# A change to a kernel

A Trainium2 kernel in Tile for eight cores. Each change is traced through the code before it is run; then its result is given, and at the end why.

## The inputs

From the reference program:

~~~python
kernel_name = 'mk_decoder_postln_d1_seqx_r8_5c6ec9'
~~~

The reference program's inputs, by name, type and shape, before any split over the cores:

~~~text
x: bfloat16 [16, 64, 256]
ctx_1024: bfloat16 [16, 64, 128]
L0_attn_Wq: bfloat16 [256, 256]
L0_attn_Wk: bfloat16 [256, 256]
L0_attn_Wv: bfloat16 [256, 256]
L0_attn_Wo: bfloat16 [256, 256]
L0_attn_Wbeta: bfloat16 [256, 16]
L0_attn_ln_w: bfloat16 [16, 16]
L0_attn_ln_b: bfloat16 [16, 16]
L0_attn_Wg1: bfloat16 [256, 16]
L0_attn_Wg2: bfloat16 [16, 256]
L0_attn_norm_w: bfloat16 [256]
L0_xattn_Wq: bfloat16 [256, 2048]
L0_xattn_Wk: bfloat16 [128, 2048]
L0_xattn_Wv: bfloat16 [128, 2048]
L0_xattn_Wo: bfloat16 [2048, 256]
L0_xattn_gq: bfloat16 [128]
L0_xattn_gk: bfloat16 [128]
L0_ffn_w_gate_up: bfloat16 [1408, 256]
L0_ffn_w_down: bfloat16 [256, 704]
~~~

## The kernel

This version passes the check below. Parts that the changes do not touch are left out, as marked.

~~~python
from contextlib import ExitStack, contextmanager
import numpy as np
import ml_dtypes
from concourse import mybir
import concourse.bass as bass
F32 = mybir.dt.float32
BF = mybir.dt.bfloat16
AF = mybir.ActivationFunctionType
OP = mybir.AluOpType
AX = mybir.AxisListType
ENG = mybir.EngineType
MAGIC = 12582912.0
# ... lines 13 to 20 left out
def bc(ap, shape):
    return ap.to_broadcast(shape)
def kernel(tc, ins, outs):
    nc = tc.nc
    V, S, G, T = nc.vector, nc.scalar, nc.gpsimd, nc.tensor
    out = outs[0]
    idx = np.arange(128)
    p16 = idx % 16
    same = (idx[:, None] // 16) == (idx[None, :] // 16)
    trim = np.ones((128, 64), np.float32)
    trim[:, 0:16] = p16[:, None] <= np.arange(16)[None, :]
    cen = (p16[:, None] == np.arange(16)[None, :]) - 1.0 / 16
    selg = np.zeros((128, 128), np.float32)
    selg[idx // 16, idx] = 1.0
    onec = np.zeros((128, 79), np.float32)
    onec[:, [15, 47]] = 1.0
    sel2 = (idx[:, None] % 32) == np.arange(16)[None, :]
    table = np.concatenate([np.eye(128), same, trim, cen, selg, onec, sel2], axis=1).astype(ml_dtypes.bfloat16)
    ctab = nc.inline_tensor(table, name="ctab")
    etab = nc.inline_tensor(np.eye(128).astype(np.float32), name="etab")
    with tc.tile_pool(name="w", bufs=1) as W, tc.tile_pool(name="ps", bufs=1, space=bass.MemoryType.PSUM) as P:
        def sb(shape, dt=F32, name=None):
            return W.tile(shape, dt, name=name)
        _n = [0]
        def ps(dt=F32, n=512, parts=128, tag="g"):
            _n[0] += 1
            return P.tile([parts, n], dt, name=f"{tag}{_n[0]}", tag=tag, bufs={"g": 4, "x": 2}[tag])
        kp = lambda nm: ins[nm][:, :].rearrange("(k p) n -> p k n", p=128)
        hb = lambda nm: ins[nm][:, :].rearrange("(h g) e -> (g e) h", h=2)
        x_sb = sb([128, 256], BF, "x_sb")
        nc.sync.dma_start(out=x_sb[:], in_=ins["x"][:, :, :].rearrange("b t f -> (b t) f"))
        ct = sb([128, 559], BF, "ct")
        nc.scalar.dma_start(out=ct[:], in_=ctab[:, :])
        ident, bdmask, trimask, cenm = ct[:, 0:128], ct[:, 128:256], ct[:, 256:320], ct[:, 320:336]
        selg, onec, sel2 = ct[0:8, 336:464], ct[:, 464:543], ct[0:64, 543:559]
        wk = sb([128, 2, 256], BF, "wk")
        nc.sync.dma_start(out=wk[:], in_=kp("L0_attn_Wk"))
        wbeta = sb([128, 2, 16], BF, "wbeta")
        nc.scalar.dma_start(out=wbeta[:], in_=kp("L0_attn_Wbeta"))
# ... lines 60 to 67 stand in the diff
        w2 = sb([32, 704], BF, "w2")
        nc.sync.dma_start(out=w2[:], in_=ins["L0_ffn_w_down"][:, :])
        wq = sb([128, 2, 256], BF, "wq")
# ... lines 71 to 76 stand in the diff
        nc.gpsimd.dma_start(out=wg2[:], in_=ins["L0_attn_Wg2"][:, :])
        ctx_sb = sb([128, 128], BF, "ctx_sb")
        nc.sync.dma_start(out=ctx_sb[:], in_=ins["ctx_1024"][:, :, :].rearrange("b t f -> (b t) f"))
        xwk = sb([128, 2048], BF, "xwk")
        nc.sync.dma_start(out=xwk[:], in_=ins["L0_xattn_Wk"][:, :])
        gq = sb([128, 1], BF, "gq")
        nc.gpsimd.dma_start(out=gq[:], in_=ins["L0_xattn_gq"][:].rearrange("(p o) -> p o", o=1))
        gk = sb([128, 1], BF, "gk")
        nc.gpsimd.dma_start(out=gk[:], in_=ins["L0_xattn_gk"][:].rearrange("(p o) -> p o", o=1))
        nw = sb([128, 2], BF, "nw")
        nc.gpsimd.dma_start(out=nw[:], in_=ins["L0_attn_norm_w"][:].rearrange("(j r) -> r j", j=2))
# ... lines 88 to 90 left out
        nc.sync.dma_start(out=xwv[:], in_=ins["L0_xattn_Wv"][:, :])
# ... lines 92 to 94 left out
        nc.sync.dma_start(out=xwo[:], in_=ins["L0_xattn_Wo"][:, :].rearrange("(h p) n -> p h n", p=128))
        eyef = sb([128, 128], F32, "eyef")
        nc.sync.dma_start(out=eyef[:], in_=etab[:, :])
        def const(val, nm, dt=F32):
            t = sb([128, 1], dt, nm)
            G.memset(t[:], val)
            return t
        eps6 = const(1e-6, "eps6")
        eps5 = const(1e-5, "eps5")
        ones = const(1.0, "ones", BF)
        nmag = const(-MAGIC, "nmag")
        nl128 = const(-float(np.log(128.0)), "nl128")
        ln2 = const(float(np.log(2.0)), "ln2")
        def rsqrt(outap, inap, scale, eps, tmp):
            S.activation(tmp, inap, AF.Ln, bias=eps, scale=scale)
            return S.activation(outap, tmp, AF.Exp, scale=-0.5)
        def sigmoid(outap, inap, clampt, bias=0.0):
            V.tensor_scalar(clampt, inap, -1.0, 40.0, OP.mult, OP.min)
            S.activation(clampt, clampt, AF.Exp)
            S.activation(clampt, clampt, AF.Ln, bias=1.0)
            return S.activation(outap, clampt, AF.Exp, scale=-1.0, bias=bias)
        H2 = lambda ap, fh: ap.rearrange("p (c f x) -> p c f x", c=4, f=2)[:, :, fh, :]
        C = lambda t, c: t[:, 64 * c:64 * c + 64]
        fe = lambda ap: ap.rearrange("p (f e) -> p f e", f=4)
        b16 = lambda ap: bc(ap.unsqueeze(2), [128, 4, 16])
        bd = lambda nm, cs: {c: sb([128, 4, 128], BF, f"{nm}{c}") for c in cs}
        t0b, keb, knb, vb = bd("t0b", range(4)), bd("keb", range(4)), bd("knb", (1, 2, 3)), bd("vb", range(4))
        v4 = [sb([128, 64], BF, f"v{c}") for c in range(4)]
        aq = [sb([128, 4, 4 - c, 16], BF, f"aq{c}") for c in range(4)]
        ch = {c: sb([128, 3, 64], F32, f"ch{c}") for c in (1, 2, 3)}
        akk = {(a, c): sb([128, 4, 128], BF, f"akk{a}{c}") for c in (1, 2, 3) for a in range(c)}
        M = {}
        def proj(p, off, lhs):
            for fh in range(2):
                for k in range(2):
                    T.matmul(H2(p[:, off:off + 256], fh), lhs(k, fh), xT[:, k, :], start=k == 0, stop=k == 1)
        def expand(eng, dst, src):
            return eng.tensor_tensor(out=dst[:].rearrange("p f (g d) -> p f g d", g=8),
                                     in0=bc(src.rearrange("p (f d) -> p f d", f=4).unsqueeze(2), [128, 4, 8, 16]),
# ... lines 134 to 156 stand in the diff
            pav = pa[:, 0:64 * n].rearrange("p (f x) -> p f x", f=4)
            for f in range(4):
                T.matmul(pav[:, f, :], keb[c][:, f, :], qTn[:].rearrange("p (c f t) -> p c f t", c=4, f=4)[:, c:4, f, :], start=True, stop=True)
            return lambda: V.tensor_tensor(out=aq[c][:].rearrange("p f c t -> p f (c t)"), in0=pav,
                                           in1=bc(trimask[:, 0:16 * n].unsqueeze(1), [128, 4, 16 * n]), op=OP.mult)
        def mm_o(c):
            for f in range(4):
                fs = slice(16 * f, 16 * f + 16)
                if c < 3:
# ... lines 166 to 175 stand in the diff
            V.tensor_reduce(out=s1[:], in_=fe(pb[:, 0, :]), op=OP.add, axis=AX.X)
            lt = sb([128, 4], F32, f"lt{c}")
            rR = sb([128, 2, 4], F32, f"rR{c}")
            S.activation(lt[:], s1[:], AF.Ln, bias=eps6[:], scale=1.0 / 16)
            S.activation(rR[:, 1, :], lt[:], AF.Exp, scale=-1.0)
            M["s", c] = S.activation(rR[:, 0, :], lt[:], AF.Exp, scale=-0.5)
            act()
            V.tensor_tensor(out=pb[:, 3, :], in0=pb[:, 0, :], in1=ch[c][:, 0, :], op=OP.mult)
            s3 = sb([128, 3, 4], F32, f"s3{c}")
            V.tensor_reduce(out=s3[:].rearrange("p k f -> p (k f)"), in_=pb[:, 1:4, :].rearrange("p k (f e) -> p (k f) e", f=4),
                            op=OP.add, axis=AX.X)
            V.scalar_tensor_tensor(out=fe(ch[c][:, 2, :]), in0=b16(s3[:, 0, :]), scalar=-1.0 / 16, in1=fe(pb[:, 1, :]), op0=OP.mult, op1=OP.add)
            hide()
            wt = sb([128, 2, 4], F32, f"wt{c}")
            wz = sb([128, 4], F32, f"wz{c}")
            pz = sb([128, 2, 64], F32, f"pz{c}")
            V.scalar_tensor_tensor(out=wt[:], in0=s3[:, 1:3, :], scalar=1.0 / 16, in1=rR[:], op0=OP.mult, op1=OP.mult)
            V.tensor_tensor(out=pz[:].rearrange("p k (f e) -> p k f e", f=4), in0=ch[c][:, 1:3, :].rearrange("p k (f e) -> p k f e", f=4),
                            in1=bc(rR[:].unsqueeze(3), [128, 2, 4, 16]), op=OP.mult)
# ... lines 195 to 201 stand in the diff
        tr = sb([128, 4, 256], F32, "tr")
        ogT = sb([128, 2, 2, 4, 16], BF, "ogT")
        def post(lo, hi):
            n = hi - lo
            cs = slice(64 * lo, 64 * hi)
            pQf = (pQ if lo == 0 else pQ3)[:, 0:n, :].rearrange("p c x -> p (c x)")
            ov = lambda t: t.rearrange("p (c f t) -> p c f t", c=n, f=4)
            S.activation(sqb[:, 0, cs], pQf, AF.Square)
            pr = ps()
            T.matmul(pr[:, 0:64 * n], bdmask, sqb[:, 0, cs], start=True, stop=True)
            yield
            V.tensor_tensor(out=og[:, cs], in0=pQf, in1=wsig[:, cs], op=OP.mult)
            yield
            rsqrt(tr[:, 1, cs], pr[:, 0:64 * n], 1.0 / 16, eps6[:], tr[:, 0, cs])
            yield
            V.tensor_tensor(out=og[:, cs], in0=og[:, cs], in1=tr[:, 1, cs], op=OP.mult)
            V.tensor_tensor(out=og[:, cs], in0=og[:, cs], in1=qbs[:, cs], op=OP.add)
            yield
            S.activation(sqb[:, 1, cs], og[:, cs], AF.Square)
            pr = ps()
            T.matmul(pr[:, 0:64 * n], bdmask, sqb[:, 1, cs], start=True, stop=True)
            yield
            rsqrt(tr[:, 3, cs], pr[:, 0:64 * n], 1.0 / 16, eps6[:], tr[:, 2, cs])
            yield
            V.tensor_tensor(out=ogT[:, :, :, lo:hi, :].rearrange("p f b c t -> p c (f b) t"), in0=ov(og[:, cs]), in1=ov(tr[:, 3, cs]), op=OP.mult)
            yield
        cT = sb([128, 128], BF, "cT")
        gqk = sb([128, 1], F32, "gqk")
        kTr = sb([128, 16, 128], BF, "kTr")
        xsq = sb([128, 16, 128], BF, "xsq")
        kTx = sb([128, 16, 128], BF, "kTx")
        vN = sb([128, 2, 8, 128], BF, "vN")
        hs = lambda t, g: t[:, 4 * g:4 * g + 4, :].rearrange("p h x -> p (h x)")
        def mm_k(g):
            pk = ps(tag="x")
            for i in range(4):
                h = 4 * g + i
# ... lines 239 to 245 stand in the diff
        def mm_kb(g):
            pk = ps(tag="x")
            for i in range(4):
                T.matmul(pk[:, 128 * i:128 * i + 128], bc(sel2[:, 4 * g + i:4 * g + i + 1], [64, 128]), xrh[:], start=True, stop=True)
# ... lines 250 to 256 stand in the diff
            return lambda: S.copy(vN[:, b, 4 * q:4 * q + 4, :].rearrange("p h d -> p (h d)"), pv[:])
        am1, am2 = sb([88, 2], F32, "am1"), sb([32, 1], F32, "am2")
        sc1, sc2 = sb([88, 2], F32, "sc1"), sb([32, 1], F32, "sc2")
        iv1, iv2 = sb([88, 2], F32, "iv1"), sb([32, 1], F32, "iv2")
        qq1, qq2 = sb([88, 2, 256], F32, "qq1"), sb([32, 704], F32, "qq2")
        w1q, w2q = sb([88, 2, 256], BF, "w1q"), sb([32, 704], BF, "w2q")
        pay = sb([128, 550], BF, "pay")
# ... lines 264 to 267 left out
        xc = sb([128, 256], F32, "xc")
        xst = sb([128, 6], F32, "xst")
        xmv = sb([128, 2], F32, "xmv")
        with tc.manual_schedule(engines={ENG.PE, ENG.Activation, ENG.DVE, ENG.Pool}):
            xT = sb([128, 2, 128], BF, "xT")
            pt = ps(BF, 1024)
            pt2 = ps(BF, 1024)
            for k, (p, cp) in enumerate(((pt, V.tensor_copy), (pt2, S.copy))):
                T.transpose(p[:, 0:128], x_sb[:, 128 * k:128 * k + 128], ident)
                cp(xT[:, k, :].rearrange("p (c b t) -> p b c t", c=4, b=2), p[:, 0:128].rearrange("p (b c t) -> p b c t", b=2, c=4))
            wbr = sb([128, 2, 256], BF, "wbr")
            V.tensor_copy(wbr[:].rearrange("p k (h e) -> p (k h) e", e=16), bc(wbeta[:].rearrange("p k h -> p (k h)").unsqueeze(2), [128, 32, 16]))
            pK, pV, pQB = ps(), ps(), ps()
            proj(pK, 0, lambda k, fh: wk[:, k, 128 * fh:128 * fh + 128])
            proj(pQB, 256, lambda k, fh: wbr[:, k, 128 * fh:128 * fh + 128])
            ksq = sb([128, 256], BF, "ksq")
            S.activation(ksq[:], pK[:, 0:256], AF.Square)
            V.tensor_reduce(out=am1[:], in_=w1[:], op=OP.max, axis=AX.X, apply_absolute_value=True)
            beta = sb([128, 256], F32, "beta")
            clamp(beta[:], pQB[:, 256:512])
            pks = ps(tag="x")
            T.matmul(pks[:, 0:256], bdmask, ksq[:], start=True, stop=True)
            pw2n = ps(tag="x")
            T.matmul(pw2n[:, 0:32], selg, lnn[:].rearrange("p h e -> p (h e)"), start=True, stop=True)
            proj(pQB, 0, lambda k, fh: wq[:, k, 128 * fh:128 * fh + 128])
            proj(pV, 0, lambda k, fh: wv[:, k, 128 * fh:128 * fh + 128])
            pg1 = ps(tag="x")
            for k in range(2):
                T.matmul(pg1[0:16, 0:128], wg1[:, k, :], xT[:, k, :], start=k == 0, stop=k == 1)
# ... lines 297 to 323 stand in the diff
            cenw = sb([128, 2, 2, 16], BF, "cenw")
            lbd = sb([128, 2, 128], BF, "lbd")
            for fh in range(2):
                G.tensor_scalar(cenf[:, fh, :], cenm, lnf[:, 0, fh:fh + 1], 0.0, OP.mult, OP.add)
# ... lines 328 to 482 stand in the diff
            tq = sb([128, 16], F32, "tq")
            rq = sb([128, 16], F32, "rq")
            def mm_xq(g):
                pq = ps()
                for i in range(4):
# ... lines 488 to 496 stand in the diff
            pT = sb([128, 8, 128], BF, "pT")
            oT = sb([128, 16, 128], BF, "oT")
            sm = sb([128, 16, 64], F32, "sm")
            ex = sb([128, 16, 64], F32, "ex")
            mx = sb([128, 16], F32, "mx")
            nb = sb([128, 16], F32, "nb")
            den = sb([128, 16], F32, "den")
# ... lines 504 to 506 left out
            def mm_s(g):
                psx[g] = ps()
                for i in range(4):
                    h = 4 * g + i
                    for b in range(2):
                        T.matmul(psx[g][64 * b:64 * b + 64, 64 * i:64 * i + 64], qTx[:, h, 64 * b:64 * b + 64], kTx[:, h, 64 * b:64 * b + 64], start=True, stop=True)
            sv = lambda g: psx[g][:, 0:256].rearrange("p (h x) -> p h x", h=4)
            def s_max(g):
                V.tensor_reduce(out=H4(mx, g), in_=sv(g), op=OP.max, axis=AX.X)
            def s_sub(g):
# ... lines 517 to 522 stand in the diff
            def s_prob(g, eng):
                V.reciprocal(H4(rden, g), H4(den, g))
                eng.tensor_tensor(out=H4(prob, g), in0=H4(ex, g), in1=bc(H4(rden, g).unsqueeze(2), [128, 4, 64]), op=OP.mult)
            def s_fused(h):
                S.activation(ex[:, h, :], psx[h // 4][:, 64 * (h % 4):64 * (h % 4) + 64], AF.Exp, scale=rq[:, h:h + 1], bias=nb[:, h:h + 1], accum_out=den[:, h:h + 1])
            def mm_p(g):
                pp = ps(BF, 1024, tag="x")
                for i in range(2):
                    T.transpose(pp[:, 128 * i:128 * i + 128], prob[:, 4 * g + 2 * i:4 * g + 2 * i + 2, :].rearrange("p h x -> p (h x)"), ident)
                S.copy(pT[:, 2 * g:2 * g + 2, :].rearrange("p h x -> p (h x)"), pp[:, 0:256])
            def mm_ov(g):
                po2 = [ps(tag="x"), ps(tag="x")]
                for i in range(4):
                    h = 4 * g + i
                    hp, par = h // 2, 64 * (h % 2)
# ... lines 538 to 567 stand in the diff
            G.tensor_tensor(out=wf[:], in0=xwo[:, :, 0:128], in1=xwo[:, :, 128:256], op=OP.add)
# ... lines 569 to 601 stand in the diff
                    T.transpose(pw[:, 176 * k + 88 * i:176 * k + 88 * i + 88], w1q[:, i, 128 * k:128 * k + 128], ident[0:88, 0:88])
            pw2 = ps(BF, 1024)
# ... lines 604 to 636 stand in the diff
            V.tensor_copy(mu2[:], pO[:, 256:257])
            V.scalar_tensor_tensor(out=y2[:], in0=pO[:, 0:256], scalar=mu2[:], in1=x1[:], op0=OP.subtract, op1=OP.add)
        def sumsq_ln(y, nm):
            junk = sb([128, 256], BF, nm + "j")
            s = sb([128, 1], F32, nm + "s")
            S.activation(junk[:], y, AF.Square, accum_out=s[:])
            l = sb([128, 1], F32, nm + "l")
            S.activation(l[:], s[:], AF.Ln, bias=eps5[:], scale=1.0 / 256)
            rr = sb([128, 1], F32, nm + "r")
            S.activation(rr[:], l[:], AF.Exp, scale=-0.5)
            return l, rr
        with tc.collective(replica_groups=[list(range(8))], shared_outs=[wall[:]], sems=1) as cc:
            (recv,) = cc.sems
            cc.remote_dma_broadcast_einops(wall[:], pay[:], remote_sem=recv, repeat="R p f -> S p R f")
            cc.wait_inc(recv, 16, acquire=[wall[:]])
        wms = sb([128, 6], F32, "wms")
        V.tensor_reduce(out=wms[:], in_=wall[:, :, 544:550].rearrange("p r i -> p i r"), op=OP.add, axis=AX.X)
# ... lines 654 to 657 left out
        V.tensor_reduce(out=ax[:], in_=y2[:], op=OP.max, axis=AX.X, apply_absolute_value=True)
# ... lines 659 to 661 left out
        V.reciprocal(ia[:], axc[:])
        ix = sb([128, 1], F32, "ix")
        V.scalar_tensor_tensor(out=ix[:], in0=r2[:], scalar=1e8, in1=ia[:], op0=OP.mult, op1=OP.min)
        xr = sb([128, 256], F32, "xr")
        V.tensor_scalar(xr[:], y2[:], ix[:], MAGIC, OP.mult, OP.add)
        sx = sb([128, 1], F32, "sx")
        V.tensor_tensor(out=sx[:], in0=axc[:], in1=r2[:], op=OP.mult)
        V.tensor_scalar(sx[:], sx[:], 1e-8, None, OP.max)
        x2 = sb([128, 256], F32, "x2")
        G.tensor_scalar(x2[:], y2[:], r2[:], 0.0, OP.mult, OP.add)
        px = ps()
        for k in range(2):
            T.transpose(px[:, 128 * k:128 * k + 128], xr[:, 128 * k:128 * k + 128], eyef[:])
        xqT = sb([128, 2, 128], BF, "xqT")
        V.tensor_scalar(xqT[:].rearrange("p k x -> p (k x)"), px[:, 0:256], MAGIC, None, OP.subtract)
        gp, up = [], []
        for t in range(2):
            for lst, base in ((gp, 0), (up, 4)):
                p = ps()
                for k in range(2):
                    T.matmul(p[:, 0:352], xqT[:, k, :], wall[:, base + 2 * t:base + 2 * t + 2, 176 * k:176 * k + 176], start=k == 0, stop=k == 1)
# ... lines 683 to 686 left out
        for t in range(2):
            sl = slice(352 * t, 352 * t + 352)
            sil = S.activation(ee[:, sl], gp[t][:, 0:352], AF.Silu, scale=sx[:])
            V.tensor_tensor(out=hh[:, sl], in0=ee[:, sl], in1=up[t][:, 0:352], op=OP.mult)
            V.tensor_reduce(out=ah2[:, t:t + 1], in_=hh[:, sl], op=OP.max, axis=AX.X, apply_absolute_value=True)
        with tc.issue_after(sil.ins):
            S.preload_act_table_set("natural_log_exp_and_others")
        ah = sb([128, 1], F32, "ah")
        V.tensor_tensor(out=ah[:], in0=ah2[:, 0:1], in1=ah2[:, 1:2], op=OP.max)
# ... lines 696 to 699 left out
        V.reciprocal(ih[:], sh[:])
        V.tensor_tensor(out=ih[:], in0=ih[:], in1=sx[:], op=OP.mult)
        hT = sb([128, 6, 128], BF, "hT")
        pd = ps()
        for t in range(2):
            n3 = 384 if t == 0 else 320
            V.tensor_scalar(hh[:, 384 * t:384 * t + n3], hh[:, 384 * t:384 * t + n3], ih[:], MAGIC, OP.mult, OP.add)
            ph = ps()
            for i in range(3):
                ii = 3 * t + i
                n = 128 if ii < 5 else 64
                T.transpose(ph[0:n, 128 * i:128 * i + 128], hh[:, 128 * ii:128 * ii + n], eyef[:])
            if t == 0:
                S.activation(hT[:, 0:3, :].rearrange("p k x -> p (k x)"), ph[:, 0:384], AF.Identity, bias=nmag[:])
            else:
                V.tensor_scalar(hT[:, 3:5, :].rearrange("p k x -> p (k x)"), ph[:, 0:256], MAGIC, None, OP.subtract)
                V.tensor_scalar(hT[0:64, 5, :], ph[0:64, 256:384], MAGIC, None, OP.subtract)
        for i in range(6):
            n = 128 if i < 5 else 64
            T.matmul(pd[:, 0:256], hT[0:n, i, :], wall[0:n, :, 352 + 32 * i:384 + 32 * i], start=i == 0, stop=i == 5, skip_group_check=True)
        for i in range(6):
            n = 128 if i < 5 else 64
            T.matmul(pd[:, 256:257], hT[0:n, i, :], wmb[0:n, i:i + 1], start=False, stop=i == 5, skip_group_check=True)
        y3 = sb([128, 256], F32, "y3")
        V.scalar_tensor_tensor(out=y3[:], in0=pd[:, 0:256], scalar=sh[:], in1=x2[:], op0=OP.mult, op1=OP.add)
        m3 = sb([128, 1], F32, "m3")
        nm3 = sb([128, 1], F32, "nm3")
        V.tensor_tensor(out=m3[:], in0=pd[:, 256:257], in1=sh[:], op=OP.mult)
# ... lines 728 to 730 left out
        S.activation(jk[:], y3[:], AF.Square, bias=nm3[:], accum_out=s3s[:])
        l3 = sb([128, 1], F32, "l3")
        r3 = sb([128, 1], F32, "r3")
        rsqrt(r3[:], s3s[:], 1.0 / 256, eps5[:], l3[:])
# ... lines 735 to 742 left out
~~~

## The check

Each version is built for the chip and then run in the instruction-level simulator with its race detector on. The run must end, and the outputs must be finite and agree with the reference within bounds. A version can fail by a data race, a semaphore race, a deadlock, NaN or inf, wrong values, a read of memory that it has not written, or a refusal by the build. The simulator fills memory that was never written with NaN and refuses most reads of bytes that still belong to an earlier tile. Tile gives a tile its slot at its first write; tiles of one tag take their slots in the order in which the code first writes them, while other ready work may be reordered; a deadlock over slots is found when the kernel is built.

## Change 1, to the kernel above

~~~diff
--- before.py
+++ after.py
@@ -60,8 +60,6 @@
         lnt = sb([128, 2, 2], BF, "lnt")
         nc.gpsimd.dma_start(out=lnt[:, 0, :], in_=hb("L0_attn_ln_w"))
         nc.gpsimd.dma_start(out=lnt[:, 1, :], in_=hb("L0_attn_ln_b"))
-        lnn = sb([8, 2, 16], BF, "lnn")
-        nc.scalar.dma_start(out=lnn[:], in_=ins["L0_attn_ln_w"][:, :].rearrange("(h g) e -> g h e", h=2))
         S.preload_act_table_set("natural_log_exp_and_others")
         w1 = sb([88, 2, 256], BF, "w1")
         nc.sync.dma_start(out=w1[:], in_=ins["L0_ffn_w_gate_up"][:, :].rearrange("(i p) n -> p i n", p=88))
@@ -71,6 +69,8 @@
         nc.sync.dma_start(out=wq[:], in_=kp("L0_attn_Wq"))
         wv = sb([128, 2, 256], BF, "wv")
         nc.sync.dma_start(out=wv[:], in_=kp("L0_attn_Wv"))
+        lnn = sb([8, 2, 16], BF, "lnn")
+        nc.gpsimd.dma_start(out=lnn[:], in_=ins["L0_attn_ln_w"][:, :].rearrange("(h g) e -> g h e", h=2))
         wg1 = sb([128, 2, 16], BF, "wg1")
         nc.gpsimd.dma_start(out=wg1[:], in_=kp("L0_attn_Wg1"))
         wg2 = sb([16, 256], BF, "wg2")
@@ -134,23 +134,30 @@
                                      in1=bc(bdmask.rearrange("p (g d) -> p g d", g=8).unsqueeze(1), [128, 4, 8, 16]), op=OP.mult)
         def clamp(outap, inap):
             V.tensor_scalar(outap, inap, -1.0, 40.0, OP.mult, OP.min)
-        def mm_c(c):
+        def mm_cb(c):
             p = P.tile([128, 64], F32, name="pC0", tag="kh", bufs=1) if c == 0 else ps()
             for f in range(4):
-                for n, (l, e) in enumerate(((t0b[c][:, f, :], 0), (t0b[c][:, f, :], 1), (lbd[:, f // 2, :], 0), (lbd[:, f // 2, :], 1))):
-                    T.matmul(p[:, 16 * f:16 * f + 16], l, cenw[:, f // 2, e, :], start=n == 0, stop=n == 3)
+                for e in range(2):
+                    T.matmul(p[:, 16 * f:16 * f + 16], lbd[:, f // 2, :], cenw[:, f // 2, e, :], start=f == 0 and e == 0, stop=False, skip_group_check=True)
+            return p
+        def mm_ct(c, p):
+            for f in range(4):
+                for e in range(2):
+                    T.matmul(p[:, 16 * f:16 * f + 16], t0b[c][:, f, :], cenw[:, f // 2, e, :], start=False, stop=e == 1, skip_group_check=True)
             return p
         def mm_a(c1, c):
             pa = ps()
             for f in range(4):
                 T.matmul(pa[:, 128 * f:128 * f + 128], keb[c1][:, f, :], knb[c][:, f, :], start=True, stop=True)
             return lambda: S.copy(akk[c1, c][:].rearrange("p f x -> p (f x)"), pa[:])
-        def mm_kh(c):
-            kh = P.tile([128, 64], F32, name=f"kh{c}", tag="kh", bufs=1)
-            M["kh", c] = kh
-            for f in range(4):
-                for c1 in range(c):
-                    M["t", c] = T.matmul(kh[:, 16 * f:16 * f + 16], akk[c1, c][:, f, :], v4[c1][:, 16 * f:16 * f + 16], start=c1 == 0, stop=c1 == c - 1)
+        def mm_kh(c, c1):
+            if c1 == 0:
+                M["kh", c] = (P.tile([128, 64], F32, name=f"kh{c}", tag="kh", bufs=1),
+                              ps() if c == 3 else P.tile([128, 64], F32, name=f"khd{c}", tag="q", bufs=1))
+            for p in M["kh", c]:
+                for f in range(4):
+                    T.matmul(p[:, 16 * f:16 * f + 16], akk[c1, c][:, f, :], v4[c1][:, 16 * f:16 * f + 16],
+                             start=c1 == 0 and f == 0, stop=c1 == c - 1, skip_group_check=True)
         def mm_q(c):
             n = 4 - c
             pa = ps()
@@ -166,10 +173,11 @@
                     T.matmul(pQ[:, c:3, fs], vb[c][:, f, :], aq[c][:, f, 0:3 - c, :], start=(c == 0 and f == 0), stop=True, skip_group_check=True)
                 T.matmul(pQ3[:, 0, fs], vb[c][:, f, :], aq[c][:, f, 3 - c, :], start=(c == 0 and f == 0), stop=True, skip_group_check=True)
         def chain(c, hide, act, pre=None):
-            kh = M["kh", c]
+            kha, kh = M["kh", c]
+            kh = kh[:, 0:64]
             pb = sb([128, 4, 64], F32, f"pb{c}")
-            S.activation(pb[:, 0, :], kh[:], AF.Square)
-            V.tensor_tensor(out=pb[:, 1:3, :], in0=bc(kh[:].unsqueeze(1), [128, 2, 64]), in1=ch[c][:, 0:2, :], op=OP.mult)
+            S.activation(pb[:, 0, :], kha[:], AF.Square)
+            V.tensor_tensor(out=pb[:, 1:3, :], in0=bc(kh.unsqueeze(1), [128, 2, 64]), in1=ch[c][:, 0:2, :], op=OP.mult)
             if pre:
                 pre()
             s1 = sb([128, 4], F32, f"s1{c}")
@@ -195,7 +203,7 @@
             V.tensor_tensor(out=wz[:], in0=wt[:, 0, :], in1=wt[:, 1, :], op=OP.add)
             V.tensor_tensor(out=pz[:, 0, :], in0=pz[:, 0, :], in1=pz[:, 1, :], op=OP.add)
             V.tensor_tensor(out=wz[:], in0=wz[:], in1=rR[:, 1, :], op=OP.mult)
-            V.tensor_tensor(out=fe(pz[:, 1, :]), in0=fe(kh[:]), in1=b16(wz[:]), op=OP.mult)
+            V.tensor_tensor(out=fe(pz[:, 1, :]), in0=fe(kh), in1=b16(wz[:]), op=OP.mult)
             M["v", c] = V.tensor_tensor(out=v4[c][:], in0=pz[:, 0, :], in1=pz[:, 1, :], op=OP.subtract)
         og = sb([128, 256], F32, "og")
         sqb = sb([128, 2, 256], BF, "sqb")
@@ -239,7 +247,7 @@
                 T.matmul(pk[:, 128 * i:128 * i + 128], xwk[:, 128 * h:128 * h + 128], cT[:], start=True, stop=True)
             return lambda: S.copy(hs(kTr, g), pk[:])
         def k_sq(g):
-            V.tensor_tensor(out=hs(xsq, g), in0=hs(kTr, g), in1=hs(kTr, g), op=OP.mult)
+            G.tensor_tensor(out=hs(xsq, g), in0=hs(kTr, g), in1=hs(kTr, g), op=OP.mult)
         def mm_ks(g):
             for h in range(4 * g, 4 * g + 4):
                 T.matmul(pks2[0:64, 0:128], onec[:, 15 - h:79 - h], xsq[:, h, :], start=h == 0, stop=h == 15)
@@ -250,7 +258,7 @@
             return lambda: V.scalar_tensor_tensor(out=hs(kTx, g), in0=hs(kTr, g), scalar=gqk[:], in1=pk[:], op0=OP.mult, op1=OP.mult)
         def mm_v(n):
             b, q = n // 2, n % 2
-            pv = ps(tag="x")
+            pv = ps()
             xv = xwv[:].rearrange("p (q h i d) -> p q i h d", q=2, h=4, i=2)
             for i in range(2):
                 T.matmul(pv[64 * i:64 * i + 64, :], cT[:, 64 * b:64 * b + 64], xv[:, q, i, :, :], start=True, stop=True)
@@ -297,27 +305,23 @@
             V.tensor_reduce(out=am2[:], in_=w2[:], op=OP.max, axis=AX.X, apply_absolute_value=True)
             ktl = sb([128, 256], F32, "ktl")
             rk = sb([128, 256], F32, "rk")
-            for c in (1, 2, 3):
-                S.activation(ch[c][:, 0, :].rearrange("p (h b e) -> p h b e", h=2, b=2),
-                             bc(pw2n[:, 0:32].rearrange("p (h e) -> p h e", h=2).unsqueeze(2), [128, 2, 2, 16]), AF.Square)
             S.activation(ktl[:], pks[:, 0:256], AF.Ln, bias=eps6[:])
             S.activation(beta[:], beta[:], AF.Exp)
             S.activation(rk[:], ktl[:], AF.Exp, scale=-0.5)
             S.activation(beta[:], beta[:], AF.Ln, bias=1.0)
             sq = sb([128, 256], F32, "sq")
-            clamp(sq[:], pQB[:, 0:256])
             g1T = sb([16, 128], BF, "g1T")
             S.copy(g1T[:], pg1[0:16, 0:128])
             S.activation(beta[:], beta[:], AF.Exp, scale=-1.0, bias=ln2[:])
-            S.activation(sq[:], sq[:], AF.Exp)
             pg = ps(tag="x")
             for fh in range(2):
                 T.matmul(H2(pg[:, 0:256], fh), wg2[:, 128 * fh:128 * fh + 128], g1T[:], start=True, stop=True)
             pc = ps(BF, 1024, tag="x")
             T.transpose(pc[:, 0:128], ctx_sb[:], ident)
-            S.activation(sq[:], sq[:], AF.Ln, bias=1.0)
             S.copy(cT[:], pc[:, 0:128])
-            S.activation(sq[:], sq[:], AF.Exp, scale=-1.0)
+            for c in (1, 2, 3):
+                S.activation(ch[c][:, 0, :].rearrange("p (h b e) -> p h b e", h=2, b=2),
+                             bc(pw2n[:, 0:32].rearrange("p (h e) -> p h e", h=2).unsqueeze(2), [128, 2, 2, 16]), AF.Square)
             lnf = sb([128, 2, 2], F32, "lnf")
             G.tensor_copy(lnf[:], lnt[:])
             cenf = sb([128, 2, 16], F32, "cenf")
@@ -328,155 +332,169 @@
                 G.tensor_scalar(lbd[:, fh, :], bdmask, lnf[:, 1, fh:fh + 1], 0.0, OP.mult, OP.add)
             G.tensor_copy(cenw[:, :, 0, :], cenf[:])
             G.tensor_tensor(out=cenw[:, :, 1, :], in0=cenf[:], in1=cenw[:, :, 0, :], op=OP.subtract)
+            kTn = sb([128, 256], BF, "kTn")
+            V.tensor_tensor(out=kTn[:], in0=pK[:, 0:256], in1=rk[:], op=OP.mult)
+            clamp(sq[:], pQB[:, 0:256])
+            expand(V, knb[1], C(kTn, 1))
+            expand(G, knb[2], C(kTn, 2))
             lbB = sb([128, 256], F32, "lbB")
             for fh in range(2):
                 G.tensor_copy(H2(lbB[:], fh), bc(lnf[:, 1, fh:fh + 1].unsqueeze(2), [128, 4, 32]))
-            kTn = sb([128, 256], BF, "kTn")
-            V.tensor_tensor(out=kTn[:], in0=pK[:, 0:256], in1=rk[:], op=OP.mult)
-            expand(V, knb[1], C(kTn, 1))
-            expand(G, knb[2], C(kTn, 2))
             kTe = sb([128, 256], BF, "kTe")
             V.scalar_tensor_tensor(out=kTe[:], in0=kTn[:], scalar=-1.0, in1=beta[:], op0=OP.mult, op1=OP.mult)
-            expand(V, keb[0], C(kTe, 0))
-            a01 = mm_a(0, 1)
-            a01()
             t0 = sb([128, 256], BF, "t0")
             V.tensor_tensor(out=t0[:], in0=kTn[:], in1=pV[:, 0:256], op=OP.subtract)
+            expand(V, keb[0], C(kTe, 0))
+            S.activation(sq[:], sq[:], AF.Exp)
+            S.activation(sq[:], sq[:], AF.Ln, bias=1.0)
+            k0 = mm_k(0)
+            pC0 = mm_cb(0)
+            a01 = mm_a(0, 1)
+            k0()
+            k_sq(0)
+            a01()
             expand(V, t0b[0], C(t0, 0))
             expand(G, t0b[2], C(t0, 2))
-            pQ = P.tile([128, 4, 64], F32, name="pQ", tag="q", bufs=1)
-            pC0 = mm_c(0)
+            mm_ct(0, pC0)
             expand(V, t0b[1], C(t0, 1))
             V.tensor_scalar(v4[0][:], pC0[:, 0:64], float(1e-6 ** -0.5), None, OP.mult)
-            mm_kh(1)
-            pC1 = mm_c(1)
+            pC1 = mm_ct(1, mm_cb(1))
             S.copy(ch[1][:, 1, :], pC1[:, 0:64])
+            mm_kh(1, 0)
+            S.activation(sq[:], sq[:], AF.Exp, scale=-1.0)
             expand(V, keb[1], C(kTe, 1))
             expand(G, keb[2], C(kTe, 2))
             expand(G, knb[3], C(kTn, 3))
-            a12, a02 = mm_a(1, 2), mm_a(0, 2)
-            k0 = mm_k(0)
+            a02, a12 = mm_a(0, 2), mm_a(1, 2)
             sig = sb([128, 256], F32, "sig")
             qTn = sb([128, 256], BF, "qTn")
+            pC2 = mm_cb(2)
             def act1():
                 a02()
                 a12()
-                pC2 = mm_c(2)
-                S.activation(sig[:], sig[:], AF.Exp)
+                mm_ct(2, pC2)
                 S.copy(ch[2][:, 1, :], pC2[:, 0:64])
-            def hide1():
-                V.tensor_tensor(out=qTn[:], in0=sq[:], in1=pQB[:, 0:256], op=OP.mult)
-            chain(1, hide1, act1, lambda: clamp(sig[:], pg[:, 0:256]))
-            k0()
+            chain(1, lambda: None, act1)
             expand(G, vb[0], v4[0][:])
             expand(G, t0b[3], C(t0, 3))
+            mm_kh(2, 0)
+            mm_kh(2, 1)
+            V.tensor_tensor(out=qTn[:], in0=sq[:], in1=pQB[:, 0:256], op=OP.mult)
+            clamp(sig[:], pg[:, 0:256])
+            k1 = mm_k(1)
             q0 = mm_q(0)
-            mm_kh(2)
-            q0()
-            q1 = mm_q(1)
             a03, a13, a23 = mm_a(0, 3), mm_a(1, 3), mm_a(2, 3)
-            k1 = mm_k(1)
+            pC3 = mm_cb(3)
             def act2():
                 a03()
                 a13()
                 a23()
-                pC3 = mm_c(3)
-                S.activation(sig[:], sig[:], AF.Ln, bias=1.0)
+                mm_ct(3, pC3)
                 S.copy(ch[3][:, 1, :], pC3[:, 0:64])
-                S.activation(sig[:], sig[:], AF.Exp, scale=-1.0)
-            chain(2, q1, act2)
+                S.activation(sig[:], sig[:], AF.Exp)
+            chain(2, lambda: None, act2)
+            k_sq(1)
             expand(G, vb[1], v4[1][:])
             expand(G, keb[3], C(kTe, 3))
-            mm_kh(3)
-            q2 = mm_q(2)
+            mm_kh(3, 0)
+            mm_kh(3, 1)
+            mm_kh(3, 2)
+            q0()
+            expand(V, vb[2], v4[2][:])
+            q1 = mm_q(1)
+            pQ = P.tile([128, 4, 64], F32, name="pQ", tag="q", bufs=1)
             pQ3 = ps()[:, 0:64].unsqueeze(1)
             wsig = sb([128, 256], F32, "wsig")
             qbs = sb([128, 256], F32, "qbs")
             G.tensor_tensor(out=qbs[:], in0=qTn[:], in1=lbB[:], op=OP.add)
+            g0 = post(0, 3)
+            def act3():
+                S.activation(sig[:], sig[:], AF.Ln, bias=1.0)
+                S.activation(sig[:], sig[:], AF.Exp, scale=-1.0)
+                k1()
+            chain(3, q1, act3)
+            k2 = mm_k(2)
+            q2 = mm_q(2)
             for fh in range(2):
                 G.tensor_scalar(H2(wsig[:], fh), H2(sig[:], fh), lnf[:, 0, fh:fh + 1], 0.0, OP.mult, OP.add)
             G.tensor_tensor(out=qbs[:], in0=qbs[:], in1=sig[:], op=OP.mult)
-            expand(V, vb[2], v4[2][:])
             q2()
-            q3 = mm_q(3)
             mm_o(0)
             mm_o(1)
             mm_o(2)
-            g0 = post(0, 3)
-            def act3():
-                k1()
-                next(g0)
-            chain(3, q3, act3)
             expand(V, vb[3], v4[3][:])
+            q3 = mm_q(3)
+            q3()
             mm_o(3)
             next(g0)
+            k2()
+            next(g0)
+            next(g0)
             g3 = post(3, 4)
-            next(g0)
-            k2 = mm_k(2)
-            k2()
-            next(g3)
-            next(g0)
-            V.tensor_scalar(sc1[:], am1[:], 1.0 / 127.0, 1e-8, OP.mult, OP.max)
-            V.tensor_scalar(sc2[:], am2[:], 1.0 / 127.0, 1e-8, OP.mult, OP.max)
-            V.reciprocal(iv1[:], sc1[:])
-            V.reciprocal(iv2[:], sc2[:])
             next(g3)
             next(g0)
             next(g3)
-            k_sq(0)
-            next(g0)
-            next(g3)
-            k3 = mm_k(3)
             next(g3)
             next(g0)
-            next(g3)
-            k3()
             G.tensor_copy(nwf[:], nw[:])
             for j in range(2):
                 G.tensor_scalar(wop[:, j, 0:256], woa[:, j, :], nwf[:, j:j + 1], 0.0, OP.mult, OP.add)
+            next(g3)
+            next(g3)
+            next(g0)
             V.tensor_reduce(out=wsum[:], in_=wop[:, :, 0:256], op=OP.add, axis=AX.X)
+            next(g3)
+            next(g0)
             V.tensor_scalar(wop[:, :, 256], wsum[:], 1.0 / 256, None, OP.mult)
             next(g3)
+            k3 = mm_k(3)
+            k3()
             py = ps()
             for j in range(2):
                 T.matmul(py[:, 0:257], ogT[:, j, :, :, :].rearrange("p b c t -> p (b c t)"), wop[:, j, :], start=j == 0, stop=j == 1)
-            for i in range(2):
-                G.tensor_scalar(qq1[:, i, :], w1[:, i, :], iv1[:, i:i + 1], MAGIC, OP.mult, OP.add)
-                G.tensor_scalar(w1q[:, i, :], qq1[:, i, :], MAGIC, sc1[:, i:i + 1], OP.subtract, OP.mult)
-            G.tensor_scalar(qq2[:], w2[:], iv2[:], MAGIC, OP.mult, OP.add)
-            G.tensor_scalar(w2q[:], qq2[:], MAGIC, sc2[:], OP.subtract, OP.mult)
-            G.memset(pay[64:128, 512:544], 0.0)
             V.bn_stats(out=xst[:], in_=x_sb[:])
-            k_sq(1)
+            k_sq(2)
+            k_sq(3)
+            G.tensor_tensor(out=gqk[:], in0=gq[:], in1=gk[:], op=OP.mult)
+            G.tensor_scalar(gqk[:], gqk[:], float(1.0 / np.sqrt(128.0)), 0.0, OP.mult, OP.add)
+            V.tensor_scalar(sc1[:], am1[:], 1.0 / 127.0, 1e-8, OP.mult, OP.max)
             V.bn_aggr(out=xmv[:], in_=xst[:])
+            V.tensor_scalar(sc2[:], am2[:], 1.0 / 127.0, 1e-8, OP.mult, OP.max)
             V.tensor_scalar(xc[:], x_sb[:], xmv[:, 0:1], None, OP.subtract)
+            pks2 = P.tile([64, 128], F32, name="pks2", tag="kh", bufs=1)
+            for g in range(3):
+                mm_ks(g)
             y1b = sb([128, 256], BF, "y1b")
             y1 = sb([128, 256], F32, "y1")
             mu1 = sb([128, 1], F32, "mu1")
+            vv0, vv1 = mm_v(0), mm_v(1)
+            vv0()
             V.tensor_copy(mu1[:], py[:, 256:257])
-            k_sq(2)
+            V.reciprocal(iv1[:], sc1[:])
+            V.reciprocal(iv2[:], sc2[:])
             V.scalar_tensor_tensor(out=y1b[:], in0=py[:, 0:256], scalar=mu1[:], in1=xc[:], op0=OP.subtract, op1=OP.add)
-            pks2 = P.tile([64, 128], F32, name="pks2", tag="kh", bufs=1)
-            for g in range(3):
-                mm_ks(g)
+            vv1()
+            mm_ks(3)
             x1T = sb([128, 2, 128], BF, "x1T")
             p1 = ps(BF, 1024)
             for k in range(2):
                 T.transpose(p1[:, 128 * k:128 * k + 128], y1b[:, 128 * k:128 * k + 128], ident)
-            S.copy(x1T[:].rearrange("p k x -> p (k x)"), p1[:, 0:256])
-            k_sq(3)
-            V.scalar_tensor_tensor(out=y1[:], in0=py[:, 0:256], scalar=mu1[:], in1=xc[:], op0=OP.subtract, op1=OP.add)
-            mm_ks(3)
             xtl = sb([64, 128], F32, "xtl")
             xrr = sb([64, 128], F32, "xrr")
             xrh = sb([64, 128], BF, "xrh")
             rsqrt(xrr[:], pks2[:], 1.0 / 128, eps5[0:64, :], xtl[:])
+            S.copy(x1T[:].rearrange("p k x -> p (k x)"), p1[:, 0:256])
+            V.scalar_tensor_tensor(out=y1[:], in0=py[:, 0:256], scalar=mu1[:], in1=xc[:], op0=OP.subtract, op1=OP.add)
             V.tensor_copy(xrh[:], xrr[:])
             V.tensor_tensor(out=xrh[32:64, :], in0=xrr[32:64, :], in1=xrh[32:64, :], op=OP.subtract)
             n1j, n1s, l1, r1 = sb([128, 256], BF, "n1j"), sb([128, 1], F32, "n1s"), sb([128, 1], F32, "l1"), sb([128, 1], F32, "r1")
             R1d, hl1, x1 = sb([128, 1], F32, "R1d"), sb([128, 1], F32, "hl1"), sb([128, 256], F32, "x1")
-            G.tensor_tensor(out=gqk[:], in0=gq[:], in1=gk[:], op=OP.mult)
-            G.tensor_scalar(gqk[:], gqk[:], float(1.0 / np.sqrt(128.0)), 0.0, OP.mult, OP.add)
+            for i in range(2):
+                G.tensor_scalar(qq1[:, i, :], w1[:, i, :], iv1[:, i:i + 1], MAGIC, OP.mult, OP.add)
+                G.tensor_scalar(w1q[:, i, :], qq1[:, i, :], -MAGIC, sc1[:, i:i + 1], OP.add, OP.mult)
+            G.tensor_scalar(qq2[:], w2[:], iv2[:], MAGIC, OP.mult, OP.add)
+            G.tensor_scalar(w2q[:], qq2[:], -MAGIC, sc2[:], OP.add, OP.mult)
+            G.memset(pay[64:128, 512:544], 0.0)
             qTx = sb([128, 16, 128], BF, "qTx")
             sqT = sb([128, 16, 128], BF, "sqT")
             pss = P.tile([128, 16], F32, name="pss", tag="q", bufs=1)
@@ -488,9 +506,10 @@
                     h = 4 * g + i
                     for k in range(2):
                         T.matmul(pq[:, 128 * i:128 * i + 128], xwq[:, k, 128 * h:128 * h + 128], x1T[:, k, :], start=k == 0, stop=k == 1)
-                S.copy(hs(qTx, g), pq[:])
+                return lambda: S.copy(hs(qTx, g), pq[:])
             def q_sq(g):
                 V.tensor_tensor(out=hs(sqT, g), in0=hs(qTx, g), in1=hs(qTx, g), op=OP.mult)
+            def mm_pss(g):
                 for h in range(4 * g, 4 * g + 4):
                     T.matmul(pss[:, h:h + 1], sqT[:, h, :], ones[:], start=True, stop=True)
             prob = sb([128, 16, 64], BF, "prob")
@@ -517,6 +536,7 @@
                 V.tensor_tensor(out=H4(sm, g), in0=sv(g), in1=bc(H4(mx, g).unsqueeze(2), [128, 4, 64]), op=OP.subtract)
             def s_mul(g, eng):
                 eng.tensor_tensor(out=H4(sm, g), in0=H4(sm, g), in1=bc(H4(rq, g).unsqueeze(2), [128, 4, 64]), op=OP.mult)
+            def s_exp(g):
                 S.activation(H4(ex, g), H4(sm, g), AF.Exp)
             def s_den(g):
                 V.tensor_reduce(out=H4(den, g), in_=H4(ex, g), op=OP.add, axis=AX.X)
@@ -538,30 +558,46 @@
                     for b in range(2):
                         T.matmul(po2[i % 2][:, 128 * (i // 2) + 64 * b:128 * (i // 2) + 64 * b + 64], vN[par:par + 64, b, hp, :],
                                  pT[par:par + 64, hp, 64 * b:64 * b + 64], start=True, stop=True)
-                for par, cp in enumerate((V.tensor_copy, S.copy)):
-                    cp(oT[:, 4 * g + par:4 * g + 4:2, :], po2[par][:, 0:256].rearrange("p (h x) -> p h x", h=2))
+                def evac():
+                    for par, cp in enumerate((V.tensor_copy, S.copy)):
+                        cp(oT[:, 4 * g + par:4 * g + 4:2, :], po2[par][:, 0:256].rearrange("p (h x) -> p h x", h=2))
+                return evac
             def mm_w(g):
                 for h in range(4 * g, 4 * g + 4):
                     T.matmul(pO[:, 0:256], oT[:, h, :], xwo[:, h, :], start=h == 0, stop=h == 15, skip_group_check=True)
                     T.matmul(pO[:, 256:257], oT[:, h, :], womb[:, h:h + 1], start=False, stop=h == 15, skip_group_check=True)
+            def rq_part(lo, hi):
+                S.activation(tq[:, lo:hi], pss[:, lo:hi], AF.Ln, bias=eps5[:], scale=R1d[:])
+                S.activation(rq[:, lo:hi], tq[:, lo:hi], AF.Exp, scale=-0.5, bias=hl1[:])
+            e0 = mm_xq(0)
             kb0, kb1 = mm_kb(0), mm_kb(1)
+            e1 = mm_xq(1)
             kb0()
+            S.activation(n1j[:], y1[:], AF.Square, accum_out=n1s[:])
+            e0()
             kb1()
-            mm_xq(0)
+            q_sq(0)
             kb2 = mm_kb(2)
-            q_sq(0)
+            e1()
+            mm_pss(0)
+            mm_s(0)
             kb2()
-            mm_xq(1)
+            q_sq(1)
+            e2 = mm_xq(2)
+            S.activation(l1[:], n1s[:], AF.Ln, bias=eps5[:], scale=1.0 / 256)
+            s_max(0)
             kb3 = mm_kb(3)
-            q_sq(1)
-            kb3()
-            S.activation(n1j[:], y1[:], AF.Square, accum_out=n1s[:])
-            mm_s(0)
-            mm_xq(2)
-            S.activation(l1[:], n1s[:], AF.Ln, bias=eps5[:], scale=1.0 / 256)
-            S.activation(r1[:], l1[:], AF.Exp, scale=-0.5)
+            mm_pss(1)
+            mm_s(1)
             S.activation(R1d[:], l1[:], AF.Exp, scale=-1.0, bias=nl128[:])
             S.activation(hl1[:], l1[:], AF.Copy, scale=-0.5)
+            e2()
+            s_sub(0)
+            rq_part(0, 8)
+            q_sq(2)
+            e3 = mm_xq(3)
+            s_max(1)
+            S.activation(r1[:], l1[:], AF.Exp, scale=-0.5)
             G.tensor_scalar(x1[:], y1[:], r1[:], 0.0, OP.mult, OP.add)
             womb = sb([128, 16], BF, "womb")
             wf = sb([128, 16, 128], F32, "wf")
@@ -569,33 +605,18 @@
             for n in (64, 32, 16, 8, 4, 2, 1):
                 G.tensor_tensor(out=wf[:, :, 0:n], in0=wf[:, :, 0:n], in1=wf[:, :, n:2 * n], op=OP.add)
             G.tensor_scalar(womb[:], wf[:, :, 0], 1.0 / 256, 0.0, OP.mult, OP.add)
-            s_max(0)
-            q_sq(2)
-            mm_xq(3)
-            vv0, vv1 = mm_v(0), mm_v(1)
-            mm_s(1)
-            s_max(1)
+            s_mul(0, V)
+            kb3()
+            mm_pss(2)
+            mm_s(2)
+            e3()
+            s_exp(0)
             q_sq(3)
-            mm_s(2)
+            s_sub(1)
+            s_max(2)
+            mm_pss(3)
             mm_s(3)
-            S.activation(tq[:], pss[:], AF.Ln, bias=eps5[:], scale=R1d[:])
-            S.activation(rq[:], tq[:], AF.Exp, scale=-0.5, bias=hl1[:])
-            s_sub(0)
-            s_sub(1)
-            vv0()
-            vv1()
-            s_mul(0, V)
             s_mul(1, V)
-            s_max(2)
-            s_max(3)
-            V.scalar_tensor_tensor(out=nb[:, 8:16], in0=mx[:, 8:16], scalar=-1.0, in1=rq[:, 8:16], op0=OP.mult, op1=OP.mult)
-            vv2, vv3 = mm_v(2), mm_v(3)
-            for h in (8, 9):
-                s_fused(h)
-            vv2()
-            vv3()
-            for h in (10, 11):
-                s_fused(h)
             pw = ps(BF, 1024)
             for k in range(2):
                 for i in range(2):
@@ -604,33 +625,49 @@
             for i in range(6):
                 n = 128 if i < 5 else 64
                 T.transpose(pw2[0:n, 32 * i:32 * i + 32], w2q[:, 128 * i:128 * i + n], ident[0:32, 0:32])
+            vv2 = mm_v(2)
+            rq_part(8, 16)
+            s_exp(1)
+            s_den(0)
+            vv2()
+            s_max(3)
+            V.scalar_tensor_tensor(out=nb[:, 8:16], in0=mx[:, 8:16], scalar=-1.0, in1=rq[:, 8:16], op0=OP.mult, op1=OP.mult)
+            vv3 = mm_v(3)
+            s_prob(0, V)
+            for h in (8, 9):
+                s_fused(h)
+            s_den(1)
+            mm_p(0)
+            s_prob(1, V)
+            vv3()
+            for h in (10, 11):
+                s_fused(h)
+            mm_p(1)
+            ov0 = mm_ov(0)
             V.tensor_copy(pay[:, 0:352], pw[:, 0:352])
             V.tensor_copy(pay[:, 352:512], pw2[:, 0:160])
             V.tensor_copy(pay[0:64, 512:544], pw2[0:64, 160:192])
             with nc.allow_low_precision(reason="column means of the quantised weights"):
                 V.tensor_reduce(out=pay[:, 544:550], in_=pay[:, 352:544].rearrange("p (i o) -> p i o", i=6), op=OP.add, axis=AX.X)
-            s_den(0)
-            s_prob(0, V)
-            mm_p(0)
-            s_den(1)
-            s_prob(1, V)
-            mm_p(1)
             s_prob(2, V)
             for h in (12, 13):
                 s_fused(h)
-            mm_ov(0)
+            mm_p(2)
+            ov0()
+            ov1 = mm_ov(1)
             for h in (14, 15):
                 s_fused(h)
+            ov1()
             pO = P.tile([128, 512], F32, name="pO", tag="q", bufs=1)
-            mm_p(2)
-            mm_ov(1)
+            mm_w(0)
+            ov2 = mm_ov(2)
             s_prob(3, V)
-            mm_w(0)
             mm_p(3)
-            mm_ov(2)
+            ov2()
             mm_w(1)
-            mm_ov(3)
             mm_w(2)
+            ov3 = mm_ov(3)
+            ov3()
             mm_w(3)
             y2 = sb([128, 256], F32, "y2")
             mu2 = sb([128, 1], F32, "mu2")
~~~

### Trace

1. The diff, in order.
 - `lnn` load moves from the scalar queue to the gpsimd queue, after `wv`; same `[8, 2, 16]` shape.
 - `mm_c` splits into `mm_cb` (lbd terms, one `start`) and `mm_ct` (t0b terms, no start), one bank of 64 columns.
 - `mm_kh(c, c1)` writes two tiles: tag "kh", and a duplicate in tag "q" or, for c == 3, "g".
 - `chain` reads `kha` for Square and `kh` for the DVE work.
 - `k_sq` moves to Pool; `mm_v` moves from tag "x" to "g".
 - In the prologue, the three `ch[c][:, 0, :]` Squares, which read `pw2n`, move from before `ktl` to after `S.copy(cT[:], pc[:, 0:128])`. The `sq` clamp and activations move later.
 - In the body, `clamp(sig[:], pg[:, 0:256])` moves from `pre` of chain 1 to after chain 1; mm_k, post and mm_q are reordered.
 - In the tail, `mm_xq` and `mm_ov` return evacuations, `q_sq` splits off `mm_pss`, `rq_part` works in halves, and the quantisation uses `-MAGIC` with `OP.add`.

2. `lnn`: is it written before its first read? The DMA into `lnn` precedes `T.matmul(pw2n[:, 0:32], selg, lnn[:]...)` in the text, and Tile inserts the wait. Pool reaches PE data only through SBUF here, so the operand is legal.

3. `mm_cb`/`mm_ct` accumulation, f = 0: the e = 0 matmul has start=True and clears the bits of the bank. For f = 1 to 3 the bits are clear, so the first matmul overwrites and the second adds; the t0b pair then adds. The Trainium skill gives exactly this idiom for groups in disjoint columns with `first_mm` on the first matmul only. Each group gets 4 terms, as before. In `mm_kh`, c = 3, c1 = 0, f = 0 starts and c1 = 1, 2 accumulate; for c = 1 the first matmul starts and all are last. Sums are intact.

4. `k_sq` on Pool: `G.tensor_tensor(out=hs(xsq, g), in0=hs(kTr, g), ...)` touches only SBUF tiles `kTr` and `xsq`. That closes the PSUM question.

5. Tag "x" in the prologue has 2 slots. The tiles in order of first write on PE are `pks`, `pw2n`, `pg1`, `pg`, `pc`. Their readers in the changed version:
 - `pks`: `S.activation(ktl[:], pks[:, 0:256], AF.Ln, ...)`.
 - `pw2n`: the three ACT Squares into `ch[c]`, now after the `cT` copy.
 - `pg1`: `S.copy(g1T[:], pg1[0:16, 0:128])`.
 - `pg`: `clamp(sig[:], pg[:, 0:256])`, on DVE.
 - `pc`: `S.copy(cT[:], pc[:, 0:128])`.

6. Running it. `pks` takes slot 0 and `pw2n` slot 1. `pg1` needs a slot; the `ktl` Ln releases slot 0, so `pg1` takes 0. ACT then runs the beta Exp, rk Exp, beta Ln and `g1T` copy, which releases slot 0. `pg` takes slot 0, as `pw2n` still holds 1. Next PE reaches `T.transpose(pc[:, 0:128], ctx_sb[:], ident)`, the first write of `pc`. Both slots are held: 0 by `pg`, 1 by `pw2n`.

7. Can `pw2n` release? Its only readers are the Squares, written on ACT after `S.copy(cT[:], pc[:, 0:128])`. That copy needs the transpose into `pc`, which needs a slot. The region is `tc.manual_schedule(engines={ENG.PE, ENG.Activation, ENG.DVE, ENG.Pool})`, which puts ACT in the written order, and the Trainium skill calls ScalarE's queue strict FIFO. So the Squares cannot overtake the copy.

8. Can `pg` release instead? Its reader `clamp(sig[:], ...)` now stands on DVE after `chain(1, lambda: None, act1)`. Chain 1 has `V.tensor_reduce(out=s1[:], in_=fe(pb[:, 0, :]), ...)`, which reads ACT's Square of `kha`, an ACT instruction behind the blocked `cT` copy. The DVE queue is in order, so the clamp waits too. PE is also stopped at the `pc` transpose, ahead of `pC0` and `a01`. No way out remains.

9. Does another choice of slot help? If slots rotate strictly, `pg` follows `pw2n` in slot 1. Then the `pg` matmul waits for the Squares, the Squares stand behind the `cT` copy, and the copy stands behind the `pc` transpose, later on PE than `pg`. The cycle closes one tile earlier. In the old text the Squares preceded the `ktl` Ln, so `pw2n` was free before `pg` and `pc`. The moved lines make the difference.

10. The remaining slots, "g" with 4. At `pC3 = mm_cb(3)` the live tiles are `q0`, `a03`, `a13`, `a23`, so a fifth is asked for. The `a03()` copy inside `act2` needs only chain 2's first activations, whose `mm_kh(2, 1)` stands earlier on PE, so a slot is released without `pC3`. That one is a stall only. `pQ` in tag "q" follows `khd2`, whose last DVE read is in chain 2, written before. `vv0`, `vv1`, `py` and `p1` make 4.

11. The tail: `s_exp(0)` follows `s_mul(0, V)`, and `rq_part(0, 8)` follows `mm_pss(0)` and `mm_pss(1)`. `R1d` and `hl1` are written before it. `w1q` from `-MAGIC` with `OP.add` gives the same value as the subtraction did.

12. Weighing: the cycle of PE (`pc` transpose), slot of `pw2n`, ACT (Squares behind the `cT` copy) is certain under the written engine order, and a deadlock over slots is found when the kernel is built, before any value is computed. The main doubt is whether the schedule may reorder the ready Squares despite the manual order. The forecast is a deadlock.

Verdict before the run: it deadlocks (chance of passing: 7 in 100).

### Result

The version deadlocked.

~~~text
concourse.bass_interp.DeadlockException: Deadlock detected!
Tile x10_274 (needed by I-275, InstMatmult from kernel.py::320) is waiting for a slot of tag 'x' of pool 'ps' (bufs=2); all of that tag's slots are held by x7_247, x9_271.
If the tiles on a line above must be live at the same time, raise bufs= for their tag or give some of them another tag.
Core 0, ins I-276, InstTensorCopy from kernel.py::321 deadlocked waiting for instruction I-275, InstMatmult from kernel.py::320 to complete in instruction I-276
Core 0, ins I-277, InstActivation from kernel.py::323 deadlocked waiting for instruction I-276, InstTensorCopy from kernel.py::321 to start in instruction I-277
Core 0, ins I-278, InstActivation from kernel.py::323 deadlocked waiting for instruction I-277, InstActivation from kernel.py::323 to start in instruction I-278
Core 0, ins I-279, InstActivation from kernel.py::323 deadlocked waiting for instruction I-278, InstActivation from kernel.py::323 to start in instruction I-279
Core 0, ins I-304, InstActivation from kernel.py::348 deadlocked waiting for instruction I-279, InstActivation from kernel.py::323 to start in instruction I-304
Core 0, ins I-305, InstActivation from kernel.py::349 deadlocked waiting for instruction I-304, InstActivation from kernel.py::348 to complete in instruction I-305
Core 0, ins I-307, InstMatmult from kernel.py::247 deadlocked waiting for instruction I-276, InstTensorCopy from kernel.py::321 to complete in instruction I-307
Core 0, ins I-307, InstMatmult from kernel.py::247 deadlocked waiting for instruction I-275, InstMatmult from kernel.py::320 to start in instruction I-307
Core 0, ins I-308, InstMatmult from kernel.py::247 deadlocked waiting for instruction I-276, InstTensorCopy from kernel.py::321 to complete in instruction I-308
Core 0, ins I-308, InstMatmult from kernel.py::247 deadlocked waiting for instruction I-307, InstMatmult
~~~

## Trying a fix

Steps 6 to 8 found it: x10 is `pc` (I-275), x7 is `pw2n`, x9 is `pg`; I-277 to I-279 are its Squares behind the `cT` copy I-276. The moved Squares must precede that copy; they need only earlier PE work. The message is cut.

~~~diff
--- before.py
+++ after.py
@@ -319,8 +319,8 @@
             pc = ps(BF, 1024, tag="x")
             T.transpose(pc[:, 0:128], ctx_sb[:], ident)
-            S.copy(cT[:], pc[:, 0:128])
             for c in (1, 2, 3):
                 S.activation(ch[c][:, 0, :].rearrange("p (h b e) -> p h b e", h=2, b=2),
                              bc(pw2n[:, 0:32].rearrange("p (h e) -> p h e", h=2).unsqueeze(2), [128, 2, 2, 16]), AF.Square)
+            S.copy(cT[:], pc[:, 0:128])
             lnf = sb([128, 2, 2], F32, "lnf")
             G.tensor_copy(lnf[:], lnt[:])
~~~

The Squares release `pw2n` without needing `pg` or `pc`, so `pc` gets its slot; `mm_k(0)` then takes the one its copy frees. No space is added. A hidden slot fault is the risk: `vv2` is a fifth "g" tile beside two score tiles, `pw` and `pw2`, but the DVE copies into `pay` free one without it. `mm_p(2)` likewise gets a slot from the DVE half of `ov0`. A pass is likely. Chance of passing: 88 in 100.

The patched version read memory that it had not written, or went out of bounds.

~~~text
concourse.bass_interp.WorkerFailure: Worker process crashed during simulation: 1 (exit code 1), 2 (exit code 1), 3 (exit code 1), 4 (exit code 1), 5 (exit code 1), 6 (exit code 1), 7 (exit code 1), 8 (exit code 1)
Worker 1 raised RuntimeError: Attempt to read data for sbuf tensor kTr_196 (id: 72) accessed memory that's uninitialized
(The other workers' errors are in this exception's `raised`, and on stderr.)
~~~

### A second try, on top of the first

The first cause was right: the build's deadlock is gone, and a fault it hid now shows, a read of unwritten `kTr`. `kTr` is written four heads at a time by the copy that `mm_k(g)` returns. `k_sq(1)` reads heads 4 to 7 and stands after `chain(2, lambda: None, act2)`, but `k1()`, which writes them, runs only inside `act3`, in chain 3. A read with no earlier write in the text has nothing to wait for. Change 1 placed `k_sq(1)` there. The other groups hold: `k0()`, `k2()` and `k3()` precede `k_sq(0)`, `k_sq(2)` and `k_sq(3)`, and all four copies precede every `mm_kb`. The repair must put `k_sq(1)` after `k1()`. Moving it behind chain 3 keeps it on Pool, keeps ACT's order, and still precedes `mm_ks(1)`.

~~~diff
--- before.py
+++ after.py
@@ -394,5 +394,4 @@
                 S.activation(sig[:], sig[:], AF.Exp)
             chain(2, lambda: None, act2)
-            k_sq(1)
             expand(G, vb[1], v4[1][:])
             expand(G, keb[3], C(kTe, 3))
@@ -414,4 +413,5 @@
                 k1()
             chain(3, q1, act3)
+            k_sq(1)
             k2 = mm_k(2)
             q2 = mm_q(2)
~~~

`k_sq(1)` now follows the copy that fills heads 4 to 7, so Tile orders the read behind it. No tile or slot is added, and the copy rests only on `mm_k(1)`, earlier on PE, so Pool closes no cycle. Other moved readers were recounted: `aq`, `sig`, `vN`, `sqT`, `kTx` and `oT` are written first, and both `post` generators take seven steps. Values remain a small risk. Chance of passing: 91 in 100.

The patched version passed the check.

The runs confirm that moving the Squares removes the slot cycle, and that moving `k_sq(1)` as well removes the unwritten read; the patched version was not run on a chip. Both faults are cured. What is given up is the Squares' place behind the `cT` copy and the earlier place of `k_sq(1)` in Pool's order. "The moved Squares must precede that copy" is too strong: an earlier `clamp(sig[:], pg[:, 0:256])` on DVE would also free a slot. The copy in `k1()` does not rest only on `mm_k(1)`: on ACT it also stands behind the earlier activations of chain 3, none of which needs `k_sq(1)`.

## Why change 1 failed

The rule that decides the deadlock is the message's own: a tile waits while all its tag's slots are held. The order of the readers comes from the code. Before the change the Squares stood before `S.activation(ktl[:], ...)`, ahead of every consumer of the later "x" tiles.

The second fault has another rule: Tile orders a read only behind writes that the code has already written. Before the change all of `k_sq` stood after chain 3, and so after `k1()`.

The build of the failing version stops while the instructions are being ordered, so no program exists and nothing of it reaches a chip.

The trace in hindsight. The forecast was right. Steps 6 to 8 decided it and hold: both holders and the waiting transpose match the message. The conditional alternative in step 9, strict rotation of slots, was a guess; the message shows `x9` already holding a slot, so that case did not occur.

The trace missed a second fault. Step 4 checked `k_sq` only for PSUM operands, and not whether each group's writer still came first. The deadlock hid this fault until the first try removed it. The patched version, with `k_sq(1)` behind `chain(3, q1, act3)`, passes.

The result settles the doubt in step 12: ready Squares do not overtake the written ACT order.

To carry over. When readers of a pool tile are moved down an in-order engine under `tc.manual_schedule`, list for each later tile of that tag the tiles that hold the slots and their readers, and check that the readers of at least one holder can finish without waiting, directly or through another engine, for that later tile. For each moved read or write, also check that the writer call still comes first in the text.
